# A change to a kernel

A Trainium2 kernel in raw Bass for eight cores. Each change is traced through the code before it is run; then its result is given, and at the end why.

## The inputs

From the reference program:

~~~python
kernel_name = 'mk_decoder_postln_d2_seqx_r8_44b737'
~~~

The reference program's inputs, by name, type and shape, before any split over the cores:

~~~text
x: float32 [32, 64, 256]
ctx_1024: float32 [32, 64, 128]
mask_BxS2_bf1: bool [32, 64]
L0_attn_Wq: float32 [256, 256]
L0_attn_Wk: float32 [16, 256]
L0_attn_Wv: float32 [16, 256]
L0_attn_Wo: float32 [256, 256]
L0_xattn_Wq: float32 [256, 2048]
L0_xattn_Wk: float32 [128, 2048]
L0_xattn_Wv: float32 [128, 2048]
L0_xattn_Wo: float32 [2048, 256]
L0_xattn_gq: float32 [128]
L0_xattn_gk: float32 [128]
L0_ffn_w_gate: int8 [256, 1024]
L0_ffn_w_up: int8 [256, 1024]
L0_ffn_w_down: int8 [1024, 256]
L0_ffn_s_gate: float32 [1024]
L0_ffn_s_up: float32 [1024]
L0_ffn_s_down: float32 [256]
L1_attn_Wq_c: float32 [256, 64]
L1_attn_Wq_up: float32 [64, 2048]
L1_attn_Wk: float32 [256, 128]
L1_attn_Wv: float32 [256, 128]
L1_attn_W_comp: float32 [4096, 128]
L1_attn_q_norm_w: float32 [128]
L1_attn_k_norm_w: float32 [128]
L1_attn_sink: float32 [16]
L1_attn_Wg: float32 [4, 512, 256]
L1_attn_Wo: float32 [1024, 256]
L1_xattn_Wq: float32 [256, 2048]
L1_xattn_Wk: float32 [128, 1024]
L1_xattn_Wv: float32 [128, 1024]
L1_xattn_Wo: float32 [2048, 256]
L1_ffn_wq_gate: int32 [704, 256]
L1_ffn_s_gate: float32 [704]
L1_ffn_wq_up: int32 [704, 256]
L1_ffn_s_up: float32 [704]
L1_ffn_wq_down: int32 [256, 704]
L1_ffn_s_down: float32 [256]
~~~

## The kernel

This version passes the check below. Parts that the changes do not touch are left out, as marked.

~~~python
from contextlib import ExitStack
import concourse.bass as bass
from concourse import mybir
F32 = mybir.dt.float32
BF16 = mybir.dt.bfloat16
F32R = mybir.dt.float32r
I32 = mybir.dt.int32
I8 = mybir.dt.int8
U8 = mybir.dt.uint8
ALU = mybir.AluOpType
ACT = mybir.ActivationFunctionType
AX = mybir.AxisListType
NCORES = 8
P = 128
B, T, D = 32, 64, 256
CB = B // NCORES
CN = CB * T
NT = CN // P
KD = D // P
H, HD = 16, 128
NP = H // 2
NU = H // 4
# ... lines 23 to 29 left out
FF1N = 704
FF1P = 6 * P
KEY_BANK = {("kt0", 2): 4, ("kt0", 3): 5, ("kt0", 6): 4, ("kt0", 7): 5}
def step_order():
# ... lines 34 to 40 stand in the diff
    behind = [("v1", 4, 0), ("va", 0), ("v1", 4, 1), ("v1", 5, 0), ("vt1", 3), ("v1", 5, 1)] + valued1(3)
    rest = [("k1", i) for i in range(4)] + [("q1", i) for i in range(NP)]
    steps, uses, at = early + late + rope + behind + rest, {}, {}
    fixed = dict(KEY_BANK)
    fixed.update((("w0", u, l), l) for u in range(NU) for l in both)
    fixed.update((("q0", i), i % 2) for i in range(NP))
# ... lines 47 to 49 left out
    fixed.update(zip(behind, (1, 0, 7, 1, 0, 7, 1, 0, 1, 7)))
    for n, name in enumerate(steps):
        b = fixed[name] if name in fixed else (0, 1, 7)[n % 3] if n < len(early) else n % 2
        uses[b] = uses.get(b, 0) + 1
# ... lines 54 to 59 stand in the diff
        self.eng, self.sem, self.n = eng, sem, 0
    def count(self, ins):
        ins.then_inc(self.sem, 1)
        self.n += 1
        return self.n
    def then(self, ins):
        self.eng.wait_ge(self.sem, self.count(ins))
def build(nc, a, out):
    ctx = ExitStack()
    step_no = {name: n for name, (n, _, _) in STEP_AT.items()}
    with ctx:
        def sb(name, shape, dt=F32):
            return ctx.enter_context(nc.sbuf_tensor(name, shape, dt))
        def sem(name):
            return ctx.enter_context(nc.semaphore(name))
# ... lines 75 to 95 left out
        X = sb("X", [P, NT, D])
        first = sb("first", [P, 800])
        early = sb("early", [P, 456])
        late = sb("late", [P, 828])
        Y = sb("Y", [P, NT, D])
        VT = sb("VT", [P, 2, 2 * CN])
        Eflat = sb("E", [P, 2 * 8 * W1])
        PT = sb("PT", [P, 1024])
# ... lines 104 to 123 left out
        bst = sb("bst", [P, NT, 6])
        mv = sb("mv", [P, NT, 2])
        std, rstd = sb("std", [P, NT]), sb("rstd", [P, NT])
        cks = sb("cks", [16, 4])
        eps = sb("eps", [P, 4])
        eps5, eps6, eps6b, minus128 = (eps[:, i:i + 1] for i in range(4))
        ps = ctx.enter_context(nc.psum_tensor("ps", [P, 8, 512], F32))
        XT, a0k_w, a0v_w = view(first, 0, KD, CN), view(first, 512, KD, P), view(first, 768, KD, 16)
        ident, causal, headmask, ctxT = view(early, 0, P), view(early, P, T), view(early, 192, 8), view(early, 200, CN)
# ... lines 133 to 146 left out
        VO = S3[:].rearrange("p (q b n) -> p q b n", b=CB, n=D)
# ... lines 148 to 152 left out
        wg_w, wo_w = view(S6, 0, H, D), view(S6, 4096, 8, D)
# ... lines 154 to 173 left out
        PTx = PT[:].rearrange("p (s q t m) -> p s q t m", s=2, q=2, t=NT)
# ... lines 175 to 178 left out
        x_hi, x_lo = (r[:, 0:KD * CN].rearrange("p (k n) -> p k n", k=KD) for r in (HI, LO))
        f1_raw = [f1_f32[:, 1408 * j:1408 * (j + 1)].rearrange("p (k n) -> p k n", n=FF1N) for j in range(2)]
        f1_parts = ((f1d, f1_f32[:, 2816:4096].rearrange("p (j n) -> p j n", n=D), slice(0, P), (slice(0, 5), slice(None))),
                    (f1d, f1_tail[0:64], slice(0, 64), (5, slice(None))),
                    (f1g, f1_raw[0], slice(0, P), (slice(None), slice(0, FF1N))),
                    (f1u, f1_raw[1], slice(0, P), (slice(None), slice(0, FF1N))))
        h_hi, h_lo = (r[:, KD * CN:2 * KD * CN].rearrange("p (k n) -> p k n", k=2) for r in (HI, LO))
        (d_x, d_first, d_early, d_a0, d_a0o, d_xv, d_xq, d_const, d_f0, d_l1, d_l1o, d_up, d_comp, d_x1, d_kw, d_x1q, d_f1, d_ck, d_out) = (
            sem("d_" + n) for n in ("x", "first", "early", "a0", "a0o", "xv", "xq", "const", "f0", "l1", "l1o", "up", "comp", "x1", "kw",
                                    "x1q", "f1", "ck", "out"))
        d_xk, d_xo = [sem(f"d_xk{i}") for i in range(2)], [sem(f"d_xo{i}") for i in range(2)]
        v_own, a_own, g_own = sem("v_own"), sem("a_own"), sem("g_own")
# ... lines 191 to 197 stand in the diff
            sem("a0_" + n) for n in ("w", "qmm", "kmm", "vmm", "q", "k", "vbd", "kbd"))
        k_sq, k_red, k_ln, k_rs, k_norm = (sem("k_" + n) for n in ("sq", "red", "ln", "rs", "norm"))
        q_sq, q_sum, r_ln, r_row, r_T, r_rq, r_scale = (sem(n) for n in ("q_sq", "q_sum", "r_ln", "r_row", "r_T", "r_rq", "r_scale"))
        rope_done, plain_done, rot_read = sem("rope_done"), sem("plain_done"), sem("rot_read")
        f0_cvt, f1_cvt, f1_hi, f1_int = (sem(n) for n in ("f0_cvt", "f1_cvt", "f1_hi", "f1_int"))
        q1_whi, q1_wlo, q1_xhi, q1_xlo = (sem("q1_" + n) for n in ("whi", "wlo", "xhi", "xlo"))
        g_mm, g_cp = sem("g_mm"), sem("g_cp")
        f_xhi, f_xlo, f_mm, f_silu, f_hid, f_hhi, f_hlo, f_down = (
            [sem(f"f{i}_{n}") for i in range(2)] for n in ("xhi", "xlo", "mm", "silu", "hid", "hhi", "hlo", "down"))
        (l_qcmm, l_qc, l_kmm, l_kcp, l_ckmm, l_cksum, l_ksq, l_ksum, l_kln, l_krs, l_keys, l_ckss, l_ckln, l_ckrs, l_ckv, l_ckT) = (
            sem("l_" + n) for n in ("qcmm", "qc", "kmm", "kcp", "ckmm", "cksum", "ksq", "ksum", "kln", "krs", "keys", "ckss", "ckln",
# ... lines 209 to 211 left out
        def unit(n, *more):
            U = Unit()
            U.s_done, U.s_free, U.exp, U.p_ready, U.t_done, U.pt_ready, U.o_done = (
                sem(f"{n}_{w}") for w in ("s_done", "s_free", "exp", "p_ready", "t_done", "pt_ready", "o_done"))
            return U, [sem(f"{n}_{w}") for w in more]
        U0, (U0.v_done, U0.ot_v) = unit("sa0", "v_done", "ot_v")
        U1, (U1.z_ready,) = unit("xa0", "z_ready")
        U3, (U3.tanh, U3.cz, U3.cexp, U3.v_done, U3.ot_a, U3.ot_v) = unit("sa1", "tanh", "cz", "cexp", "v_done", "ot_a", "ot_v")
        U4, _ = unit("xa1")
# ... lines 221 to 224 left out
        def bank(i, n=512):
            return ps[:, i, 0:n]
        def step_bank(*step):
            return STEP_AT[step][1]
        def wait_copied(eng, *step):
# ... lines 230 to 235 stand in the diff
        def _(sp):
            def load(dst, src, s):
                sp.dma_start(dst, src).then_inc(s, 16)
            load(first[:], a["first"], d_first)
# ... lines 240 to 245 left out
            for half in range(2):
                load(view(S1, 4096 + 2048 * half, 2048), a["x0_o"][:, 2048 * half:2048 * half + 2048], d_xo[half])
# ... lines 248 to 257 left out
            sp.wait_ge(y_done, 1)
            load(view(S6, 0, 6144), a["l1_o"], d_l1o)
            sp.wait_ge(step_mm, step_no["q0", NP - 1] + 1)
# ... lines 261 to 263 left out
            sp.wait_ge(y_done, 3)
# ... lines 265 to 268 left out
            sp.wait_ge(step_mm, step_no["v1", NP - 1, 1] + 1)
# ... lines 270 to 272 left out
            for n, t in enumerate((1, 0)):
                sp.wait_ge(ln_done, NT * 5 + n + 1)
                sp.dma_start(out[t], X[:, t, :]).then_inc(d_out, 16)
# ... lines 276 to 279 left out
        def _(g):
# ... lines 281 to 297 left out
            for i in range(8):
# ... lines 299 to 301 left out
                g.tensor_tensor(ksq[:, i, :], raw, raw, ALU.mult).then_inc(k_sq, 1)
# ... lines 303 to 307 left out
            for i in range(8):
                t, q = i % 2, i // 2
                raw = kraw[:, t, 4 * q:4 * q + 4, :]
                g.tensor_tensor(raw, raw, krs0[:, t, 4 * q:4 * q + 4].unsqueeze(2).broadcast_to([P, 4, HD]),
                                ALU.mult).then_inc(k_norm, 1)
            for c in range(NU):
                cut = slice(512 * c, 512 * c + 512)
                g.wait_ge(q1_whi, c + 1)
                g.tensor_tensor(x1q_lo[:, :, cut], x1q_w[:, :, cut], x1q_hi[:, :, cut].bitcast(F32), ALU.subtract).then_inc(q1_wlo, 1)
            for n, (w, src, p, at) in enumerate(f1_parts):
                g.wait_ge(f1_hi, n + 1)
                lo, hi = w[1][(p,) + at], w[0][(p,) + at].bitcast(F32)
                if n >= 2:
                    for k in range(KD):
                        g.tensor_tensor(lo[:, k], src[:, k], hi[:, k], ALU.subtract).then_inc(f1_cvt, 1)
                elif n == 0:
                    for k in range(0, 5, 2):
                        g.tensor_tensor(lo[:, k:min(k + 2, 5)], src[:, k:min(k + 2, 5)], hi[:, k:min(k + 2, 5)], ALU.subtract).then_inc(f1_cvt, 1)
                else:
                    g.tensor_tensor(lo, src, hi, ALU.subtract).then_inc(f1_cvt, 1)
            for w in f1g + f1u:
                g.tensor_scalar(w[:, :, FF1N:FF1P], ones[:].rearrange("p (k n) -> p k n", k=KD), 0.0, None, ALU.mult).then_inc(f1_cvt, 1)
            g.wait_ge(y_read, 7)
            g.tensor_tensor(Y[:, 0, :], Y[:, 0, :], X[:, 0, :], ALU.add).then_inc(y_sum, 1)
        @block.tensor
        def _(pe):
            mm = pe.matmul
            issued = []
            def step(*name):
                n = len(issued)
                assert STEPS[n] == name, (STEPS[n], name)
                issued.append(name)
                _, b, use = STEP_AT[name]
# ... lines 341 to 348 stand in the diff
                last.then_inc(xt_psum, 1)
            def cross_keys0(i):
                t, q = i % 2, i // 2
# ... lines 352 to 356 left out
                mm(bank(b), ctxT[:, t * P:(t + 1) * P], xk_w[:, q * 512:(q + 1) * 512], start=True, stop=True).then_inc(step_mm, 1)
            def cross_keysT0(i):
                b = step("kt0", i)
                pe.wait_ge(k_norm, 2 * (i // 2) + 2)
                for l in range(2):
                    for t in range(NT):
                        last = pe.transpose(ps[:, b, l * CN + t * P:l * CN + (t + 1) * P], kraw[:, t, 2 * i + l, :], ident)
                last.then_inc(step_mm, 1)
# ... lines 365 to 369 left out
            def values_out(vo, p, half, o_w, slot, shared):
                b = step(vo, p, half)
                wait_copied(pe, "vt" + vo[1], slot)
                for j in range(2):
                    for l in range(2):
                        s = 2 * half + j
                        x = VT[:, slot % 2, (p % 2 if shared else l) * CN + s * T:(p % 2 if shared else l) * CN + (s + 1) * T]
                        last = mm(ps[64 * l:64 * l + 64, b, j * D:(j + 1) * D], x, o_w[:, 2 * p + l, :], start=True, stop=True,
                                  skip_group_check=True)
                last.then_inc(step_mm, 1)
            def values0(i):
# ... lines 381 to 385 left out
                for l in range(2):
                    last = mm(ps[:, at, l * D:(l + 1) * D], xv_w[:, 2 * i + l, :], xo_w[:, 2 * i + l, :], start=True, stop=True,
                              skip_group_check=True)
# ... lines 389 to 396 left out
            def keys1(i):
                b = step("k1", i)
                for l in range(2):
                    last = mm(ps[:, b, l * CN:(l + 1) * CN], x1k_w[:, 2 * i + l, :], ctxT, start=True, stop=True, skip_group_check=True)
                last.then_inc(step_mm, 1)
            def queries(name, i, w, between=None):
                b = step(name, i)
                for l in range(2):
# ... lines 405 to 407 left out
                    for k in range(KD):
                        last = mm(ps[:, b, l * CN:(l + 1) * CN], w[:, k, h * HD:(h + 1) * HD], XT[:, k, :], start=k == 0, stop=k == 1,
                                  skip_group_check=True)
                last.then_inc(step_mm, 1)
            def square_sums(u):
                first, last_, b = ((0, 1, scale_bank(0)), (2, 3, scale_bank(1)))[u // 2]
                pe.wait_ge(q_sq, 2 * u + 2)
                for g in range(4):
                    last = mm(ps[32 * g:32 * g + 32, b, 0:CN], pick[:, 32 - u:64 - u], SQ[:, u % 2, g, :], start=u == first, stop=u == last_,
                              skip_group_check=True)
# ... lines 418 to 435 left out
            def score(U, u, b, w, keys, masked=False):
# ... lines 437 to 449 left out
                last.then_inc(U.s_done, 1)
            def turn_pairs(U, u):
                pe.wait_ge(U.p_ready, u + 1)
# ... lines 453 to 457 left out
                last.then_inc(U.t_done, 1)
            def weigh0(u):
                pe.wait_ge(U1.pt_ready, u + 1)
# ... lines 461 to 463 left out
                for t in range(NT):
                    for j in range(2):
                        for l in range(2):
                            rows = slice(64 * l, 64 * l + 64)
                            o = ps[:, at[l], :].rearrange("p (q t j m) -> p q t j m", q=2, t=NT, j=2)[:, :, t, j, :]
                            last = mm(o, ctxk[rows, 2 * t + j, :], PTx[rows, u % 2, :, t, j * T:(j + 1) * T], start=True, stop=True,
                                      skip_group_check=True)
                            if (t, j) == (1, 1):
                                last.then_inc(step_mm, 1)
            def project0(u):
                for l in range(2):
                    wait_copied(pe, "w0", u, l)
                if u == 0:
                    pe.wait_ge(y_read, 2)
                for l in range(2):
                    for q in range(2):
                        for t in range(NT):
                            last = mm(Yp[:, t, :], OTx[:, u % 2, l, q, t * P:(t + 1) * P], vo_w[:, 4 * u + 2 * q + l, :],
# ... lines 482 to 498 stand in the diff
            last.then_inc(a0_kmm, 1)
            for b in range(CB):
                for j in range(2):
                    for k in range(KD):
                        last = mm(ps[64 * j:64 * j + 64, 3, b * 32 + 16 * j:b * 32 + 16 * j + 16], XT[:, k, b * T:(b + 1) * T],
                                  a0v_w[:, k, :], start=k == 0, stop=k == 1, skip_group_check=True)
            last.then_inc(a0_vmm, 1)
            def score0(u):
# ... lines 507 to 512 left out
                if u >= 2:
                    pe.wait_ge(U0.s_free, u - 1)
# ... lines 515 to 518 left out
                last.then_inc(U0.s_done, 1)
# ... lines 520 to 522 left out
            for i in range(2):
                for k in range(KD):
                    last = mm(ps[:, 5, i * CN:(i + 1) * CN], a0q_w[:, k, i * P:(i + 1) * P], XT[:, k, :], start=k == 0, stop=k == 1,
                              skip_group_check=True)
# ... lines 527 to 535 left out
            def turn0(u):
                pe.wait_ge(U0.p_ready, u + 1)
                for m in range(4):
                    last = pe.transpose(ps[:, 3, m * P:(m + 1) * P], e0[:, u % 2, m * P:(m + 1) * P], ident)
                last.then_inc(U0.t_done, 1)
            def weigh0_self(u):
                t = u // 2
                pe.wait_ge(U0.pt_ready, u + 1)
                for m in range(4):
                    for j in range(2):
                        last = mm(ps[32 * m:32 * m + 32, 2, j * T:(j + 1) * T], v0bd[:, 2 * t + j, :], PT0[:, m * P + j * T:m * P + (j + 1) * T],
                                  start=True, stop=True, skip_group_check=True)
                last.then_inc(U0.v_done, 1)
            def project0_self(u):
                t, hf = divmod(u, 2)
# ... lines 551 to 556 stand in the diff
            turn0(0)
            values0(2)
            weigh0_self(0)
            score0(2)
# ... lines 561 to 563 left out
            weigh0_self(1)
            score0(3)
            values0(4)
            turn0(2)
            project0_self(1)
            values0(5)
            weigh0_self(2)
# ... lines 571 to 586 stand in the diff
                for i in (2 * u, 2 * u + 1):
                    wait_copied(pe, "kt0", i)
                    wait_copied(pe, "q0", i)
                if u >= 2:
                    pe.wait_ge(U1.s_free, u - 1)
# ... lines 592 to 599 stand in the diff
                    square_sums(i // 2 - 1)
                if i == 3:
                    score1(0)
                if i == 4:
# ... lines 604 to 629 left out
            def ffn(i, weights):
                L = (2, 5)[i]
# ... lines 632 to 636 left out
                for j in range(nj + 2):
# ... lines 638 to 648 left out
                    if j >= 2:
# ... lines 650 to 655 left out
                        for t, n in by_tile if i == 1 and q == nj - 1 else by_part:
# ... lines 657 to 659 left out
                            last = mm(Yp5[t] if i == 1 else Yp[:, t, :], h[0:m, q % 2, t * P:(t + 1) * P], w[2][0:m, q, :],
                                      start=n == 0 and q == 0 and (t == 0 or i == 1), stop=n == len(downs) - 1 and q == nj - 1,
                                      skip_group_check=True)
# ... lines 663 to 730 left out
            mm(ps[:, 2, 0:CN], ones[:], l1k, start=True, stop=True).then_inc(l_ksum, 1)
# ... lines 732 to 738 left out
            pe.transpose(ps[:, 2, CN:CN + 16], ckv, ident[0:16, 0:16]).then_inc(l_ckT, 1)
# ... lines 740 to 749 left out
            def group_product(u):
                pe.wait_ge(U3.ot_v, u + 1)
                pe.wait_ge(U3.ot_a, u + 1)
# ... lines 753 to 758 left out
                for half in range(KD):
                    for h in range(4):
                        last = mm(ps[:, 7, half * CN:(half + 1) * CN], wg_w[:, 4 * u + h, half * P:(half + 1) * P], OTu[:, u % 2, :, h, :],
                                  start=h == 0, stop=h == 3, skip_group_check=True)
                last.then_inc(g_mm, 1)
            def project(u):
# ... lines 765 to 775 stand in the diff
            values_out("v1", 5, 1, x1o_w, 2, True)
            for u in range(NU):
                pe.wait_ge(U3.p_ready, u + 1)
                for q in range(2):
                    for t in range(NT):
                        for l in range(2):
                            last = pe.transpose(ps[0:W1, 4 + q, (t * 2 + l) * P:(t * 2 + l + 1) * P], E[:, u % 2, (q * NT + t) * 2 + l, :], ident)
                last.then_inc(U3.t_done, 1)
# ... lines 784 to 788 left out
                pe.wait_ge(U3.pt_ready, u + 1)
# ... lines 790 to 794 left out
                for t in range(NT):
                    for j in range(2):
                        o = bank(t).rearrange("p (q l m) -> p q l m", q=2, l=2)[:, :, :, j * T:(j + 1) * T]
                        last = mm(o, vals[0:W1, 2 * t + j, :], PTl[0:W1, :, t, :, j * T:(j + 1) * T], start=True, stop=True,
                                  skip_group_check=True)
                last.then_inc(U3.v_done, 1)
                if u + 2 < NU:
                    score3(u + 2)
                if u >= 1:
                    project(u - 1)
# ... lines 805 to 813 stand in the diff
                for i in (2 * u, 2 * u + 1):
                    wait_copied(pe, "q1", i)
                if u >= 2:
                    pe.wait_ge(U4.s_free, u - 1)
                score(U4, u, 4 + u % 2, T, lambda h, s: kT1[:, h // 2, s * T:(s + 1) * T], masked=True)
            for i in range(NP):
# ... lines 820 to 824 left out
                for l in range(2):
                    h = 2 * i + l
                    for n, (w, x) in enumerate(((x1q_hi, x_hi), (x1q_lo, x_hi), (x1q_hi, x_lo))):
                        if x is x_lo and h == 0:
                            pe.wait_ge(q1_xlo, 1)
                        for k in range(KD):
                            last = mm(ps[:, b, l * CN:(l + 1) * CN], w[:, k, h * HD:(h + 1) * HD], x[:, k, :], start=n == 0 and k == 0,
                                      stop=n == 2 and k == 1, skip_group_check=True)
# ... lines 833 to 837 left out
                if i == 6:
                    turn_pairs(U4, 0)
                    score4(2)
            for u in range(1, NU):
# ... lines 842 to 852 stand in the diff
            assert len(issued) == len(STEPS)
        @block.scalar
        def _(act):
            act_ = act.activation
            def step_copy(dst, step):
                n, b, _ = STEP_AT[step]
                act.wait_ge(step_mm, n + 1)
                act_(dst, bank(b), ACT.Copy).then_inc(step_free[b], 1)
            def xt_copy(n):
# ... lines 862 to 871 stand in the diff
                act.wait_ge(q_sum, (NU // 2, NU)[n])
                act_(rrows[n], ps[:, scale_bank(n), 0:CN], ACT.Ln, scale=scale, bias=bias).then_inc(r_ln, 1)
                act.wait_ge(r_ln, n + 1)
                act_(rrows[n], rrows[n], ACT.Exp, scale=-0.5).then_inc(r_row, 1)
            def turned_scales():
# ... lines 877 to 879 left out
                act_(rq[:], rq[:], ACT.Ln, bias=eps6b).then_inc(r_ln, 1)
                act.wait_ge(r_ln, 3)
                act_(rq[:], rq[:], ACT.Exp, scale=-0.5).then_inc(r_scale, 1)
            act.preload_act_table_set("natural_log_exp_and_others")
            def exp0(u):
                act.wait_ge(U0.s_free, u + 1)
                act_(e0[:, u % 2, :], e0[:, u % 2, :], ACT.Exp, scale=0.25).then_inc(U0.exp, 1)
# ... lines 887 to 892 left out
            act_(q0T.rearrange("p a n -> p (a n)"), bank(5), ACT.Copy).then_inc(a0_q, 1)
# ... lines 894 to 899 left out
            def turned0(u):
                act.wait_ge(U0.t_done, u + 1)
                if u >= 1:
                    act.wait_ge(U0.v_done, u)
                act_(PT0, bank(3), ACT.Copy).then_inc(U0.pt_ready, 1)
# ... lines 905 to 915 left out
            act_(kss[:], kss[:], ACT.Ln, scale=1.0 / HD, bias=eps5).then_inc(k_ln, 1)
            act.wait_ge(k_ln, 1)
            act_(krs0[:], kss[:], ACT.Exp, scale=-0.5).then_inc(k_rs, 1)
            act.wait_ge(d_const, N_CONST)
            act_(gqk_c, gq_c, ACT.Copy, scale=gk_c).then_inc(gains, 1)
            act_(qkw_c, qw_c, ACT.Copy, scale=kw_c).then_inc(gains, 1)
# ... lines 922 to 924 left out
            turned0(3)
            def turned_keys(i):
                n, b, _ = STEP_AT["kt0", i]
# ... lines 928 to 936 stand in the diff
                wait_copied(act, "q0", i)
                if u >= 2:
                    act.wait_ge(q_sum, u - 1)
                act_(SQ[:, u % 2, 2 * half:2 * half + 2, :], qT[:, 2 * i:2 * i + 2, :], ACT.Square).then_inc(q_sq, 1)
            def exp_pairs(U, u):
                act.wait_ge(U.z_ready if U is U1 else U.s_free, u + 1)
                act_(E64[:, u % 2], E64[:, u % 2], ACT.Exp, scale=HD ** -0.5).then_inc(U.exp, 1)
            def turned_pairs(U, u):
                act.wait_ge(U.t_done, u + 1)
                if u >= 2 and U is U1:
                    act.wait_ge(step_mm, step_no["w0", u - 2, 1] + 1)
                elif u >= 2:
                    act.wait_ge(U.o_done, u - 1)
                act_(PTx[:, u % 2].rearrange("p q t m -> p (q t m)"), bank(2 + u % 2), ACT.Copy).then_inc(U.pt_ready, 1)
# ... lines 951 to 958 left out
            last_n, last_b, _ = STEP_AT["q0", NP - 1]
            act.wait_ge(step_mm, last_n + 1)
            act.wait_ge(q_sum, NU - 2)
            act_(SQ[:, 1, 2:4, :].rearrange("p h n -> p (h n)"), bank(last_b), ACT.Square).then_inc(q_sq, 1)
# ... lines 963 to 966 left out
            def weighed(u):
                if u >= 2:
                    act.wait_ge(U1.o_done, u - 1)
# ... lines 970 to 1019 left out
            def plain_copy(u):
                n, b, _ = STEP_AT["qn", u]
# ... lines 1022 to 1028 left out
            def turned_squares(u):
                _, b, _ = STEP_AT["qr", u]
# ... lines 1031 to 1054 left out
            def exp3(u, beside=None):
# ... lines 1056 to 1059 left out
                for q in range(2):
                    for l in range(2):
                        h = 4 * u + 2 * q + l
                        x = E[:, u % 2, 4 * q:4 * q + 4, 0:T].rearrange("p (t l) k -> p l t k", l=2)[:, l]
                        act_(x, x, ACT.Exp, scale=50.0, bias=sinkneg[:, h:h + 1]).then_inc(U3.exp, 1)
                if beside:
                    beside()
                act.wait_ge(U3.cz, u + 1)
                act_(cb[:, u % 2], cb[:, u % 2], ACT.Exp).then_inc(U3.cexp, 1)
# ... lines 1069 to 1074 left out
            for u in range(NU):
                act.wait_ge(U3.t_done, u + 1)
                if u >= 1:
                    act.wait_ge(U3.v_done, u)
                act_(PT[0:W1, :].rearrange("p (q m) -> p q m", q=2), ps[0:W1, 4:6, :], ACT.Copy).then_inc(U3.pt_ready, 1)
# ... lines 1080 to 1083 left out
                act.wait_ge(U3.v_done, u + 1)
                if u >= 2:
                    act.wait_ge(U3.o_done, u - 1)
                act_(OTu[:, u % 2, 1].rearrange("p h m -> p (h m)"), bank(1), ACT.Copy).then_inc(U3.ot_a, 1)
                if u + 2 < NU:
                    exp3(u + 2)
                if u == 0:
                    act.wait_ge(d_x1q, 16)
                    act.wait_ge(rope_done, NP)
                    act.wait_ge(d_ck, 16 * CB)
                cut = slice(512 * u, 512 * u + 512)
                act_(x1q_hi[:, :, cut], x1q_w[:, :, cut], ACT.Copy).then_inc(q1_whi, 1)
                if u == 2:
                    act.wait_ge(d_f1, 32)
                for c in ((), (), (0, 1), (2, 3))[u]:
                    part = f1_f32[:, 1024 * c:1024 * c + 1024]
# ... lines 1100 to 1111 stand in the diff
                w, src, p, at = f1_parts[n]
                act_(w[0][(p,) + at], src, ACT.Copy).then_inc(f1_hi, 1)
            for i in range(NP):
                step_copy(qT[:, 2 * i:2 * i + 2, :].rearrange("p h n -> p (h n)"), ("q1", i))
                if i in (1, 2):
                    ffn1_high(i - 1)
                if i in (3, 5):
                    exp_pairs(U4, i // 2 - 1)
                if i == 6:
                    turned_pairs(U4, 0)
            for u in range(NU):
                if u >= 1:
                    turned_pairs(U4, u)
# ... lines 1125 to 1142 stand in the diff
                else:
                    tt(Y[:], Yp, scale_row.unsqueeze(1).broadcast_to([P, NT, D]), ALU.mult).then_inc(y_read, 1)
                v.wait_ge(y_read, L + 2)
                if scale_row is not None:
                    order.then(tt(Y[:], Y[:], X[:], ALU.add))
                for t in range(NT):
                    stats = v.bn_stats(bst[:, t, :], Y[:, t, :])
                order.then(stats)
# ... lines 1151 to 1162 stand in the diff
                v.wait_ge(step_mm, step_no[step] + 1)
                return step_bank(*step)
            def values_copy(vo, p, half):
                b = step_wait((vo, p, half))
                v.tensor_copy(VO[:, p, 2 * half:2 * half + 2, :].rearrange("p b n -> p (b n)"), bank(b)).then_inc(step_free[b], 1)
            v.memset(minus128, -128.0)
            v.memset(eps5, 1e-5).then_inc(y_read, 1)
# ... lines 1170 to 1172 left out
            order.then(v.tensor_copy(identb[:], ident))
            v.tensor_copy(causalb[:], causal.unsqueeze(1).broadcast_to([P, 8, T])).then_inc(const_v, 1)
            v.wait_ge(a0_kmm, 1)
            v.tensor_copy(k0T, bank(2, CN)).then_inc(a0_k, 1)
# ... lines 1177 to 1184 left out
            def raw_keys(i):
                t, q = i % 2, i // 2
                b = step_wait(("k0", i))
                v.tensor_copy(kraw[:, t, 4 * q:4 * q + 4, :].rearrange("p h n -> p (h n)"), bank(b)).then_inc(step_free[b], 1)
            def key_sums(i):
                t, q = i % 2, i // 2
                v.wait_ge(k_sq, i + 1)
                red(kss[:, t, 4 * q:4 * q + 4], ksq[:, i, :].rearrange("p (h n) -> p h n", n=HD), AX.X, ALU.add).then_inc(k_red, 1)
            def front0(u):
                e = e0[:, u % 2, :].rearrange("p (h k) -> p h k", k=T)
                s = bank(4 + u % 2).rearrange("p (h k) -> p h k", k=T)
                v.wait_ge(U0.s_done, u + 1)
                if u >= 1:
                    v.wait_ge(U0.s_free, u)
                order.then(red(mx[:], s, AX.X, ALU.max))
                if u >= 2:
                    v.wait_ge(U0.t_done, u - 1)
                tt(e, s, over(mx[:], T), ALU.subtract).then_inc(U0.s_free, 1)
# ... lines 1203 to 1217 left out
            def divide0(u):
                e = e0[:, u % 2, :].rearrange("p (h k) -> p h k", k=T)
                v.wait_ge(U0.exp, u + 1)
                order.then(red(sm[:], e, AX.X, ALU.add))
                order.then(v.reciprocal(rs[:], sm[:]))
                tt(e, e, over(rs[:], T), ALU.mult).then_inc(U0.p_ready, 1)
# ... lines 1224 to 1228 left out
            tt(a0q_w[:, 0:KD, :], a0q_w[:, 0:KD, :], a0q_w[:, KD:2 * KD, :], ALU.add).then_inc(a0_w, 1)
# ... lines 1230 to 1238 left out
            def weighed0(u):
                v.wait_ge(U0.v_done, u + 1)
                if u >= 2:
                    v.wait_ge(U0.o_done, u - 1)
                v.tensor_copy(OT0[:, u % 2, :], bank(2, P)).then_inc(U0.ot_v, 1)
# ... lines 1244 to 1248 left out
            key_sums(6)
            divide0(2)
            weighed0(1)
            front0(3)
# ... lines 1253 to 1268 stand in the diff
                if u >= 1:
                    v.wait_ge(U.s_free, u)
                order.then(red(mx[:], s, AX.X, ALU.max))
                if beside:
                    beside()
                if u >= 2:
                    v.wait_ge(U.t_done, u - 1)
                return tt(e, s, over(mx[:], T), ALU.subtract)
            def softmax_scale(U, u):
                v.wait_ge(U.s_free, u + 1)
                tt(E64[:, u % 2], E64[:, u % 2], over(rq[:, u, :], T), ALU.mult).then_inc(U.z_ready, 1)
            def softmax_divide(U, u, masked=False):
                e = E64[:, u % 2]
                v.wait_ge(U.exp, u + 1)
# ... lines 1283 to 1287 left out
                tt(e, e, over(rs[:], T), ALU.mult).then_inc(U.p_ready, 1)
# ... lines 1289 to 1298 left out
            def turned_sums():
                v.wait_ge(r_T, 3)
                for t in range(NT):
                    parts = ps[:, scale_bank(2), t * P:(t + 1) * P].rearrange("p (i l q r) -> p r q l i", i=2, l=2, q=2)[:, 0:NU]
                    added = red(rq[:].rearrange("p u (q t l) -> p u q t l", q=2, t=NT)[:, :, :, t, :], parts, AX.X, ALU.add)
                    if t == 0:
                        order.then(added)
                added.then_inc(r_rq, 1)
                v.wait_ge(r_scale, 1)
# ... lines 1308 to 1315 stand in the diff
                    sinks()
                if i in (3, 4):
                    softmax_max(U1, i - 3).then_inc(U1.s_free, 1)
# ... lines 1319 to 1326 left out
            softmax_max(U1, 3, beside=lambda: query_scales(1)).then_inc(U1.s_free, 1)
# ... lines 1328 to 1333 left out
            def ffn(i, su, xt_no):
# ... lines 1335 to 1337 left out
                tt(x_lo.rearrange("p k n -> p (k n)"), bank(7), x_hi.rearrange("p k n -> p (k n)").bitcast(F32),
                   ALU.subtract).then_inc(f_xlo[i], 1)
                for j in range(nj + 1):
                    if j < nj:
                        m = sizes[j]
                        v.wait_ge(f_silu[i], j + 1)
                        v.scalar_tensor_tensor(out=silu_b[0:m, j % 2, :], in0=ps[0:m, 4 + j % 2, 0:CN], scalar=su[0:m, j:j + 1],
                                               in1=silu_b[0:m, j % 2, :], op0=ALU.mult, op1=ALU.mult).then_inc(f_hid[i], 1)
                    if j >= 1:
                        m = sizes[j - 1]
                        v.wait_ge(f_hhi[i], j)
                        tt(h_lo[0:m, (j - 1) % 2, :], silu_b[0:m, (j - 1) % 2, :], h_hi[0:m, (j - 1) % 2, :].bitcast(F32),
                           ALU.subtract).then_inc(f_hlo[i], 1)
# ... lines 1351 to 1379 left out
            for g in range(1, 4):
                add = tt(ckt, ckt, ps[32 * g:32 * g + 16, 5, 0:HD], ALU.add)
# ... lines 1382 to 1422 left out
            def back3(u):
# ... lines 1424 to 1427 left out
                v.wait_ge(U3.cexp, u + 1)
                csummed = order.count(red(csum[:], c, AX.X, ALU.add))
                v.wait_ge(v_own, summed)
                added = order.count(tt(sm[:], sm[:], sinkexp8[:, u, :], ALU.add))
                v.wait_ge(v_own, csummed)
                cinverse = order.count(v.reciprocal(cinv[:], csum[:]))
                v.wait_ge(v_own, added)
                inverse = order.count(v.reciprocal(rs[:], sm[:]))
                v.wait_ge(v_own, cinverse)
                tt(e[:, :, T:W1], c[:, :, 0:NB], over(cinv[:], NB), ALU.mult)
                v.wait_ge(v_own, inverse)
                tt(sw, sw, over(rs[:], T), ALU.mult).then_inc(U3.p_ready, 1)
            def group_copy(u):
                v.wait_ge(g_mm, u + 1)
                if u >= 2:
                    v.wait_ge(U3.o_done, u - 1)
                v.tensor_copy(VT[:, u % 2, :], bank(7)).then_inc(g_cp, 1)
# ... lines 1445 to 1463 left out
                    front3(u + 2)
                    compressed3(u + 2)
            group_copy(NU - 1)
# ... lines 1467 to 1473 stand in the diff
                softmax_max(U4, u).then_inc(U4.s_free, 1)
            for u in range(2):
                softmax_divide(U4, u, masked=True)
# ... lines 1477 to 1498 stand in the diff
    pos = np.arange(T, dtype=f)
    tok = np.arange(P) % T
    key = np.arange(T)
# ... lines 1502 to 1504 left out
    part = np.arange(D) % 16
# ... lines 1506 to 1590 left out
~~~

## The check

Each version is built for the chip and then run in the instruction-level simulator with its race detector on. The run must end, and the outputs must be finite and agree with the reference within bounds. A version can fail by a data race, a semaphore race, a deadlock, NaN or inf, wrong values, a read of memory that it has not written, or a refusal by the build. The simulator fills memory that was never written with NaN and refuses most reads of bytes that still belong to an earlier tile.

## Change 1, to the kernel above

~~~diff
--- before.py
+++ after.py
@@ -34,7 +34,7 @@
     both = (0, 1)
     early = [("k0", i) for i in range(8)] + [("va0", i) for i in range(8)] + [("kt0", 0), ("kt0", 1)]
     turned1, valued1 = (lambda g: [("vt1", g)]), (lambda g: [("v1", p, j) for p in (2 * g, 2 * g + 1) for j in both])
-    late = [("kt0", i) for i in range(2, 7)] + [("q0", 0), ("kt0", 7)] + [("q0", i) for i in range(1, NP)]
+    late = [("kt0", i) for i in range(2, 6)] + [("q0", 0), ("kt0", 6), ("q0", 1), ("kt0", 7)] + [("q0", i) for i in range(2, NP)]
     weighed = lambda u: [("w0", u, l) for l in both]
     late += weighed(0) + turned1(0) + weighed(1) + turned1(1) + weighed(2) + weighed(3) + valued1(0) + turned1(2) + valued1(1)
     rope = [(name, u) for u in range(NU) for name in ("qr", "qp", "qn")]
@@ -54,6 +54,8 @@
         at[name] = (n, b, uses[b])
     return steps, at
 STEPS, STEP_AT = step_order()
+BY_TILE = (0, 3, 4, 5)
+NORMS = [sum(NT if n in BY_TILE else 1 for n in range(L)) for L in range(6)]
 LAST_V1 = {b: max((n for n in STEPS if n[0] == "v1" and STEP_AT[n][1] == b), key=STEPS.index) for b in (0, 1, 7)}
 class Order:
     def __init__(self, eng, sem):
@@ -191,7 +193,8 @@
         d_ctxk, gains = sem("d_ctxk"), sem("gains")
         const_v, const_g, const_a = sem("const_v"), sem("const_g"), sem("const_a")
         step_mm, step_free = sem("step_mm"), {b: sem(f"step_free{b}") for b in (0, 1, 3, 4, 5, 7)}
-        y_sum = sem("y_sum")
+        y_sum, y0_read = sem("y_sum"), sem("y0_read")
+        y3_done, y4_done = sem("y3_done"), sem("y4_done")
         xt_psum, xt_ready = sem("xt_psum"), sem("xt_ready")
         y_done, y_read, ln_var, ln_log, ln_std, ln_done = (sem(n) for n in ("y_done", "y_read", "ln_var", "ln_log", "ln_std", "ln_done"))
         a0_w, a0_qmm, a0_kmm, a0_vmm, a0_q, a0_k, a0_vbd, a0_kbd = (
@@ -230,6 +233,7 @@
             _, b, use = STEP_AT[step]
             eng.wait_ge(step_free[b], use)
         Yp = ps[:, 6, :].rearrange("p (t n) -> p t n", n=D)
+        Y3p, Y4p = ps[:, 2, 0:D], ps[:, 0, 0:D]
         Yp5 = [ps[:, 6, 0:D], ps[:, 1, 0:D]]
         block = ctx.enter_context(nc.Block())
         @block.sync
@@ -341,8 +345,10 @@
                 if use >= 2:
                     pe.wait_ge(step_free[b], use - 1)
                 return b
-            def transposes(L):
+            def transposes(L, between=None):
                 for t in range(NT):
+                    if t == 1 and between:
+                        between()
                     pe.wait_ge(ln_done, NT * (L - 1) + t + 1)
                     for k in range(KD):
                         last = pe.transpose(ps[:, 7, k * CN + t * P:k * CN + (t + 1) * P], X[:, t, k * P:(k + 1) * P], ident)
@@ -482,17 +488,27 @@
                                       start=u == 0 and l == 0 and q == 0 and t == 0, stop=u == NU - 1 and l == 1 and q == 1,
                                       skip_group_check=True)
                 last.then_inc(y_done if u == NU - 1 else U1.o_done, 1)
-            def weigh_pairs(U, L, u):
-                pe.wait_ge(U.pt_ready, u + 1)
+            def weigh4(u):
+                pe.wait_ge(U4.pt_ready, u + 1)
                 if u == 0:
-                    pe.wait_ge(y_read, L + 1)
+                    pe.wait_ge(y_read, 5)
                 for q in range(2):
                     for t in range(NT):
                         for j in range(2):
                             last = mm(ps[64 * j:64 * j + 64, 6, t * D:(t + 1) * D], PTx[:, u % 2, q, t, j * T:(j + 1) * T],
-                                      VO[:, 2 * u + q, 2 * t + j, :], start=u == 0 and q == 0 and t == 0, stop=u == NU - 1 and q == 1,
+                                      VO[:, 2 * u + q, 2 * t + j, :], start=u == 0 and q == 0 and t == 0, stop=u == 1 and q == 1 and t == 1,
                                       skip_group_check=True)
-                last.then_inc(y_done if u == NU - 1 else U.o_done, 1)
+                last.then_inc(U4.o_done, 1)
+            def weigh4_last():
+                for t in range(NT):
+                    for u in (2, 3):
+                        pe.wait_ge(U4.pt_ready, u + 1)
+                        for q in range(2):
+                            for j in range(2):
+                                rows = slice(64 * j, 64 * j + 64)
+                                last = mm((Yp[rows, 0, :], Y4p[rows])[t], PTx[:, u % 2, q, t, j * T:(j + 1) * T], VO[:, 2 * u + q, 2 * t + j, :],
+                                          start=t == 1 and u == 2 and q == 0, stop=u == 3 and q == 1, skip_group_check=True)
+                    last.then_inc((y4_done, y_done)[t], 1)
             pe.wait_ge(d_first, 16)
             for k in range(KD):
                 last = mm(ps[:, 2, 0:CN], a0k_w[:, k, :], XT[:, k, :], start=k == 0, stop=k == 1)
@@ -551,6 +567,8 @@
                 pe.wait_ge(U0.ot_v, u + 1)
                 if u == 0:
                     pe.wait_ge(d_a0o, 16)
+                if u == 2:
+                    pe.wait_ge(y0_read, 1)
                 last = mm(Yp[:, t, :], OT0[:, u % 2, :], a0o_w[:, hf, :], start=u == 0, stop=hf == 1, skip_group_check=True)
                 last.then_inc(y_done if u == 3 else U0.o_done, 1)
             pe.wait_ge(a0_vbd, 1)
@@ -571,16 +589,16 @@
             values0(6)
             values0(7)
             turn0(3)
+            cross_keysT0(0)
+            weigh0_self(3)
             project0_self(2)
-            weigh0_self(3)
-            for i in range(2):
-                cross_keysT0(i)
+            cross_keysT0(1)
             project0_self(3)
-            for i in range(2, 6):
+            for i in range(2, 4):
                 cross_keysT0(i)
             wait_copied(pe, *max((n for n in STEPS[:STEPS.index(("q0", 0))] if step_bank(*n) == 7), key=STEPS.index))
-            transposes(1)
-            cross_keysT0(6)
+            transposes(1, lambda: cross_keysT0(4))
+            cross_keysT0(5)
             pe.wait_ge(xt_ready, 1)
             pe.wait_ge(d_xq, 16)
             def score1(u):
@@ -592,8 +610,8 @@
                 score(U1, u, 4 + u % 2, T, lambda h, s: kT0[:, h, s * T:(s + 1) * T])
             for i in range(NP):
                 queries("q0", i, xq_w, (lambda: query_scales(0)) if i == 5 else None)
-                if i == 0:
-                    cross_keysT0(7)
+                if i < 2:
+                    cross_keysT0(6 + i)
                 if i == 1:
                     pe.wait_ge(const_g, 3)
                 if i >= 2 and i % 2 == 0:
@@ -765,11 +783,18 @@
                 pe.wait_ge(g_cp, u + 1)
                 if u == 0:
                     pe.wait_ge(y_read, 4)
+                if u == NU - 1:
+                    for t in range(NT):
+                        for half in range(KD):
+                            last = mm((Yp[:, 0, :], Y3p)[t], VT[:, u % 2, half * CN + t * P:half * CN + (t + 1) * P],
+                                      wo_w[:, KD * u + half, :], start=t == 1 and half == 0, stop=half == KD - 1, skip_group_check=True)
+                        last.then_inc((y3_done, y_done)[t], 1)
+                    return
                 for half in range(KD):
                     for t in range(NT):
                         last = mm(Yp[:, t, :], VT[:, u % 2, half * CN + t * P:half * CN + (t + 1) * P], wo_w[:, KD * u + half, :],
-                                  start=u == 0 and half == 0 and t == 0, stop=u == NU - 1 and half == KD - 1, skip_group_check=True)
-                last.then_inc(y_done if u == NU - 1 else U3.o_done, 1)
+                                  start=u == 0 and half == 0 and t == 0, stop=u == NU - 2 and half == KD - 1 and t == 1, skip_group_check=True)
+                last.then_inc(U3.o_done, 1)
             values_out("v1", 4, 1, x1o_w, 2, True)
             values_out("v1", 5, 0, x1o_w, 2, True)
             turned1(3)
@@ -805,9 +830,10 @@
             group_product(NU - 1)
             keys1(0)
             project(NU - 1)
-            for i in range(1, 4):
+            for i in range(1, 3):
                 keys1(i)
             transposes(4)
+            keys1(3)
             def score4(u):
                 if u == 0:
                     wait_copied(pe, "k1", 3)
@@ -842,11 +868,13 @@
                 turn_pairs(U4, u)
                 if u == 1:
                     score4(3)
-                weigh_pairs(U4, 4, u - 1)
-            weigh_pairs(U4, 4, NU - 1)
-            for _ in range(3):
-                mm(bank(0), ident, VO[:, 0, 0:2, :].rearrange("p b n -> p (b n)"), start=True, stop=True)
-            transposes(5)
+                if u < 3:
+                    weigh4(u - 1)
+            weigh4_last()
+            def unread(n):
+                for _ in range(n):
+                    mm(bank(1), ident, VO[:, 0, 0:2, :].rearrange("p b n -> p (b n)"), start=True, stop=True)
+            transposes(5, lambda: unread(1))
             pe.wait_ge(f1_hi, 4)
             pe.wait_ge(f1_cvt, 12)
             ffn(1, [(f1g[s], f1u[s], f1d[s]) for s in range(2)])
@@ -862,10 +890,15 @@
                 act.wait_ge(xt_psum, n)
                 act_(XT.rearrange("p k n -> p (k n)"), bank(7), ACT.Copy).then_inc(xt_ready, 1)
             def ln_rstd(L):
-                act.wait_ge(ln_var, L + 1)
+                act.wait_ge(ln_var, NORMS[L] + 1)
                 act_(std[:], mv[:, :, 1], ACT.Ln, bias=eps5).then_inc(ln_log, 1)
-                act.wait_ge(ln_log, L + 1)
+                act.wait_ge(ln_log, NORMS[L] + 1)
                 act_(rstd[:], std[:], ACT.Exp, scale=-0.5).then_inc(ln_std, 1)
+            def ln_tile(L, n, t):
+                act.wait_ge(ln_var, NORMS[L] + n + 1)
+                act_(std[:, t:t + 1], mv[:, t, 1:2], ACT.Ln, bias=eps5).then_inc(ln_log, 1)
+                act.wait_ge(ln_log, NORMS[L] + n + 1)
+                act_(rstd[:, t:t + 1], std[:, t:t + 1], ACT.Exp, scale=-0.5).then_inc(ln_std, 1)
             def values_copy(vo, p, half):
                 step_copy(VO[:, p, 2 * half:2 * half + 2, :].rearrange("p b n -> p (b n)"), (vo, p, half))
             def q_scales(n, scale, bias):
@@ -928,9 +961,11 @@
                 act.wait_ge(step_mm, n + 1)
                 act_(kT0[:, 2 * i:2 * i + 2, :].rearrange("p h n -> p (h n)"), bank(b), ACT.Copy, scale=gqk_c).then_inc(step_free[b], 1)
             act.wait_ge(gains, 2)
-            for i in (0, 1, 2, 4):
+            ln_tile(0, 0, 0)
+            for i in (0, 1, 2):
                 turned_keys(i)
-            ln_rstd(0)
+            ln_tile(0, 1, 1)
+            turned_keys(4)
             xt_copy(1)
             def squares(i):
                 u, half = divmod(i, 2)
@@ -1100,12 +1135,15 @@
                     act_(part, part.bitcast(I32), ACT.Identity, bias=minus128).then_inc(f1_int, 1)
             act_(f1_tail[0:64], f1_tail[0:64].bitcast(I32), ACT.Identity, bias=minus128[0:64]).then_inc(f1_int, 1)
             act.preload_act_table_set("natural_log_exp_and_others")
-            for k in (0, 2, 3):
+            def turned_keys1(k):
                 step_copy(kT1[:, 2 * k:2 * k + 2, :].rearrange("p h n -> p (h n)"), ("k1", k))
-                if k == 0:
-                    ln_rstd(3)
+            turned_keys1(0)
+            for t in range(NT):
+                ln_tile(3, t, t)
+            turned_keys1(2)
             act.wait_ge(xt_psum, 4)
             act_(x_hi.rearrange("p k n -> p (k n)"), bank(7), ACT.Copy).then_inc(q1_xhi, 1)
+            turned_keys1(3)
             def ffn1_high(n):
                 if n == 0:
                     act.wait_ge(f1_int, 5)
@@ -1125,18 +1163,16 @@
                 if u + 2 < NU:
                     exp_pairs(U4, u + 2)
                     ffn1_high(u + 2)
-            ln_rstd(4)
+            for t in range(NT):
+                ln_tile(4, t, t)
             ffn(1, sg1, 5, 5)
             for n, t in enumerate((1, 0)):
-                act.wait_ge(ln_var, 6 + n)
-                act_(std[:, t:t + 1], mv[:, t, 1:2], ACT.Ln, bias=eps5).then_inc(ln_log, 1)
-                act.wait_ge(ln_log, 6 + n)
-                act_(rstd[:, t:t + 1], std[:, t:t + 1], ACT.Exp, scale=-0.5).then_inc(ln_std, 1)
+                ln_tile(5, n, t)
         @block.vector
         def _(v):
             order = Order(v, v_own)
             tt, ts_, red = v.tensor_tensor, v.tensor_scalar, v.tensor_reduce
-            def layer_norm(L, scale_row=None, beside=None):
+            def layer_norm(L, scale_row=None):
                 v.wait_ge(y_done, L + 1)
                 if scale_row is None:
                     tt(Y[:], Yp, X[:], ALU.add).then_inc(y_read, 1)
@@ -1151,12 +1187,32 @@
                 for t in range(NT):
                     aggregate = v.bn_aggr(mv[:, t, :], bst[:, t, :])
                 aggregate.then_inc(ln_var, 1)
-                if beside:
-                    beside()
-                v.wait_ge(ln_std, L + 1)
+                v.wait_ge(ln_std, NORMS[L] + 1)
                 for t in range(NT):
                     ts_(X[:, t, :], Y[:, t, :], mv[:, t, 0:1], rstd[:, t:t + 1], ALU.subtract, ALU.mult).then_inc(ln_done, 1)
                 v.wait_ge(ln_done, NT * (L + 1))
+            def tile_stats(t):
+                order.then(v.bn_stats(bst[:, t, :], Y[:, t, :]))
+                v.bn_aggr(mv[:, t, :], bst[:, t, :]).then_inc(ln_var, 1)
+            def tile_norm(L, n, t):
+                v.wait_ge(ln_std, NORMS[L] + n + 1)
+                ts_(X[:, t, :], Y[:, t, :], mv[:, t, 0:1], rstd[:, t:t + 1], ALU.subtract, ALU.mult).then_inc(ln_done, 1)
+                v.wait_ge(ln_done, NT * L + n + 1)
+            def last_tile_apart(L, done, apart):
+                v.wait_ge(done, 1)
+                order.then(tt(Y[:, 0, :], Yp[:, 0, :], X[:, 0, :], ALU.add))
+                partly = order.count(tt(Y[:, 1, :], Yp[:, 1, :], X[:, 1, :], ALU.add))
+                tile_stats(0)
+                if L == 4:
+                    tile_norm(L, 0, 0)
+                v.wait_ge(y_done, L + 1)
+                v.wait_ge(v_own, partly)
+                tt(Y[:, 1, :], apart, Y[:, 1, :], ALU.add).then_inc(y_read, 1)
+                v.wait_ge(y_read, L + 2)
+                tile_stats(1)
+                if L == 3:
+                    tile_norm(L, 0, 0)
+                tile_norm(L, 1, 1)
             def over(x, n):
                 return x.unsqueeze(2).broadcast_to([P, 8, n])
             def step_wait(step):
@@ -1253,16 +1309,24 @@
             key_sums(7)
             divide0(3)
             weighed0(2)
+            v.wait_ge(d_x, 16)
+            tt(Y[:, 0, :], Yp[:, 0, :], X[:, 0, :], ALU.add).then_inc(y0_read, 1)
+            v.wait_ge(y0_read, 1)
+            tile_stats(0)
             weighed0(3)
+            tile_norm(0, 0, 0)
             v.wait_ge(gains, 2)
             def turned_keys(i):
                 b = step_wait(("kt0", i))
                 v.tensor_scalar(kT0[:, 2 * i:2 * i + 2, :].rearrange("p h n -> p (h n)"), bank(b), gqk_c, None,
                                 ALU.mult).then_inc(step_free[b], 1)
-            v.wait_ge(d_x, 16)
-            layer_norm(0, beside=lambda: turned_keys(3))
+            v.wait_ge(y_done, 1)
+            tt(Y[:, 1, :], Yp[:, 1, :], X[:, 1, :], ALU.add).then_inc(y_read, 1)
+            v.wait_ge(y_read, 2)
+            tile_stats(1)
+            tile_norm(0, 1, 1)
+            turned_keys(3)
             turned_keys(5)
-            turned_keys(6)
             def softmax_max(U, u, beside=None):
                 e, s = E64[:, u % 2], bank(4 + u % 2).rearrange("p (g k) -> p g k", k=T)
                 v.wait_ge(U.s_done, u + 1)
@@ -1308,8 +1372,8 @@
             for i in range(NP - 1):
                 b = step_wait(("q0", i))
                 v.tensor_copy(qT[:, 2 * i:2 * i + 2, :].rearrange("p h n -> p (h n)"), bank(b)).then_inc(step_free[b], 1)
-                if i == 0:
-                    turned_keys(7)
+                if i < 2:
+                    turned_keys(6 + i)
                 if i == 0:
                     masks()
                 if i == 1:
@@ -1467,7 +1531,8 @@
             def second_keys():
                 b = step_wait(("k1", 1))
                 v.tensor_copy(kT1[:, 2:4, :].rearrange("p h n -> p (h n)"), bank(b)).then_inc(step_free[b], 1)
-            layer_norm(3, beside=second_keys)
+            last_tile_apart(3, y3_done, Y3p)
+            second_keys()
             v.wait_ge(q1_xhi, 1)
             tt(x_lo.rearrange("p k n -> p (k n)"), bank(7), x_hi.rearrange("p k n -> p (k n)").bitcast(F32), ALU.subtract).then_inc(q1_xlo, 1)
             for u in range(2):
@@ -1477,22 +1542,18 @@
             for u in range(2, NU):
                 softmax_max(U4, u).then_inc(U4.s_free, 1)
                 softmax_divide(U4, u, masked=True)
-            layer_norm(4)
+            last_tile_apart(4, y4_done, Y4p)
             ffn(1, su1, 5)
-            def statistics5(t):
-                order.then(v.bn_stats(bst[:, t, :], Y[:, t, :]))
-                v.bn_aggr(mv[:, t, :], bst[:, t, :]).then_inc(ln_var, 1)
             v.wait_ge(y_done, 6)
             tt(Y[:, 0, :], Yp5[0], sd1, ALU.mult).then_inc(y_read, 1)
             v.wait_ge(y_done, 7)
             order.then(tt(Y[:, 1, :], Yp5[1], sd1, ALU.mult))
             order.then(tt(Y[:, 1, :], Y[:, 1, :], X[:, 1, :], ALU.add))
-            statistics5(1)
+            tile_stats(1)
             v.wait_ge(y_sum, 1)
-            statistics5(0)
+            tile_stats(0)
             for n, t in enumerate((1, 0)):
-                v.wait_ge(ln_std, 6 + n)
-                ts_(X[:, t, :], Y[:, t, :], mv[:, t, 0:1], rstd[:, t:t + 1], ALU.subtract, ALU.mult).then_inc(ln_done, 1)
+                tile_norm(5, n, t)
 def tables():
     import numpy as np
     f = np.float32
~~~

### Trace

1. Hunks in order.
   - `late` reordered: `kt0` 6 and 7 move behind `q0` 0 and `q0` 1.
   - `BY_TILE`, `NORMS` added; semaphores `y0_read`, `y3_done`, `y4_done`; views `Y3p` (bank 2), `Y4p` (bank 0).
   - `transposes` gains `between`.
   - `weigh_pairs` becomes `weigh4` and `weigh4_last` (banks 6, 0).
   - `project0_self(2)` waits for `y0_read`; the PE order around `weigh0_self(3)`, `project0_self(2)` and `cross_keysT0` changes.
   - `project(3)` is split over banks 6 and 2; `keys1(3)` moves behind `transposes(4)`; `unread` writes bank 1.
   - ScalarE: `ln_tile`, reordered key copies. VectorE: `tile_stats`, `tile_norm`, `last_tile_apart`, layer 0 by tile, key copies 6 and 7 in the query loop.

2. Norm counts. `NORMS` = 0, 2, 3, 4, 6, 8. `ln_var` increments per layer are 2, 1, 1, 2, 2, 2, so layer 1 waits for 3, layer 2 for 4, layer 3 for 5 and 6, layer 4 for 7 and 8, layer 5 for 9 and 10. `ln_log` and `ln_std` follow the same numbers. `ln_done` gets two per layer, and `NT * L + n + 1` matches. `y_read` starts at 1 (the `eps5` memset) and gains one per layer, so `y_read, L + 2` holds and GpSimd's `y_read, 7` is still layer 5's first multiply. All agree.

3. Step order. PE issues `kt0` 2, 3, then 4 inside `transposes(1)`, 5, then `q0` 0, `kt0` 6, `q0` 1, `kt0` 7. That is exactly the new `late`. Banks: `kt0` 4 is n=20, bank 0; `kt0` 5 is n=21, bank 1; 6 and 7 are fixed to banks 4 and 5. The list length is unchanged, so later parities stay. The assert on `STEPS[n] == name` holds for these.

4. Can `score1(0)` overwrite bank 4 before `kt0` 6 is copied? It waits for `q0` 1 copied, and VectorE copies `q0` 0, then `kt0` 6, then `q0` 1 in a FIFO queue. `score1(1)` on bank 5 waits for `q0` 2, behind the copy of `kt0` 7. Closed. The bank of `scale_bank` is in left-out lines.

5. Layer 0, tile 0 read. `tt(Y[:, 0, :], Yp[:, 0, :], X[:, 0, :], ALU.add).then_inc(y0_read, 1)` follows `weighed0(2)`, whose own `o_done` wait is only 1. Is `project0_self(1)` finished? `weighed0(2)` also waits for `U0.v_done` 3, which `weigh0_self(2)` raises, and PE issues `project0_self(1)` before it. The Trainium skill's TensorE page says matmuls complete in program order, so the tile is complete. The write of tile 1 into bank 6 waits for `y0_read`. Closed.

6. The reordered PE lines: `turn0(3)`, `cross_keysT0(0)`, `weigh0_self(3)`, `project0_self(2)`. `weigh0_self(u)` always writes one place:
   `last = mm(ps[32 * m:32 * m + 32, 2, j * T:(j + 1) * T], v0bd[...], PT0[...]`, that is bank 2, columns 0 to 127, all partitions, for every u. VectorE reads the same place in `v.tensor_copy(OT0[:, u % 2, :], bank(2, P)).then_inc(U0.ot_v, 1)`. There is no second slot.
   So `weigh0_self(3)` must follow the read in `weighed0(2)`, which raises `ot_v` to 3. Before the change, `project0_self(2)` stood ahead of `weigh0_self(3)` and its `pe.wait_ge(U0.ot_v, u + 1)` = 3 gave that order. Now that wait comes after. Does anything else stand in for it?

7. The waits PE meets before `weigh0_self(3)`, tested one by one.
   - Its own `pe.wait_ge(U0.pt_ready, u + 1)` = 4. ScalarE's `turned0(3)` raises it after `t_done` 4 and `v_done` 3. `v_done` 3 says `weigh0_self(2)` wrote bank 2, not that VectorE has read it.
   - `t_done` 4 comes from `turn0(3)`, which waits for `p_ready` 4 from `divide0(3)`. VectorE's order is `key_sums(7)`, `divide0(3)`, `weighed0(2)`: the read is issued after the increment.
   - `cross_keysT0(0)` waits for `k_norm` 2, from GpSimd scaling by `krs0`, made by ScalarE's `k_rs` exponential from the `kss` sums. `key_sums(7)` precedes `weighed0(2)` too.
   - Its `step` wait is for bank 1's previous use, `va0` 5 (n=13). On VectorE nothing printed between `weighed0(2)` and `weighed0(3)` copies a value step, so that copy is earlier on VectorE or on ScalarE.
   - `ot_v` 2, waited for in `project0_self(1)`, covers only the read of u=1.
   ScalarE's three lines before `turned0(3)` and a few GpSimd lines before the `k_norm` loop are left out; no printed line there waits for `ot_v`.

8. By hand: `weigh0_self(2)` completes, `v_done` = 3. VectorE may be in `divide0(3)` or just starting the copy in `weighed0(2)`; ScalarE may at the same time pass `turned0(3)` once `p_ready` and `t_done` are 4. Then `pt_ready` = 4 frees PE to write bank 2 with u=3 while VectorE still owes or runs the copy of u=2. A PE write and a VectorE read of the same bytes have no order. The Trainium skill's PSUM page says a TensorE write beside a VectorE read in one bank and quadrant is a collision with wrong data. The actual times may separate them, but the missing edge stays on every schedule.

9. Deadlock around here: ScalarE's `ln_tile(0, 0, 0)` needs `ln_var` 1, which VectorE gives before `weighed0(3)`; `turned_keys(2)` needs `kt0` 2 after `project0_self(3)`, which needs `ot_v` 4 and `y0_read`. VectorE's `tile_norm(0, 0, 0)` needs only `ln_std` 1. No cycle.

10. Layer 3. `project(3)` adds tile 0 to bank 6 and starts tile 1 in bank 2, where `start` clears only that bank's bits. The sum is `Yp[:, 1]` plus `Y3p`. `y_read` 5 comes after `v_own` reached `partly`, so both banks are read. `turn_pairs(U4, 0)` waits for `p_ready` 1, issued later on VectorE. `score3`'s banks are left out. `second_keys` follows `last_tile_apart(3)`, which needs `transposes(4)` for nothing; no cycle. Whether `x_hi` shares bytes with `x1k_w` is in left-out lines.

11. Layer 4. `weigh4_last` writes bank 0 without its own copy wait, but `score4(3)` has already waited for `q1` 6 and 7 copied. `unread(1)` writes bank 1 after the same waits, and FFN 1 later starts that bank afresh. PE reads of `VO` come before `xt_psum`. These close.

12. Weighing. Counts, banks and the split layers hold where printed. The one fault is `weigh0_self(3)` moved ahead of the only wait for `ot_v` 3, leaving the bank 2 write unordered against the read in `weighed0(2)`. It needs no unlucky schedule for a race detector and comes early, before any output. Wrong values would follow only if the times overlap. The forecast is a data race; the doubt is an unseen wait in ScalarE's or GpSimd's left-out lines.

Verdict before the run: it fails with a data race (chance of passing: 10 in 100).

### Result

The version failed with a data race.

~~~text
PsumBankConflict: PSUM bank conflict (core 0): PE WRITE(ps) and the earlier DVE READ(ps) both use PSUM bank 2, partitions 0-31, and nothing orders them: the earlier instruction is DVE instruction #47 and engine PE is only synchronized with DVE instructions through #46.
Prior Instruction I-2194 : DVE TensorCopy wait:S[sa0_o_done]>=1 out=[dt.float32@PT_set+512:[[1024, 128], [1, 128]]] in=[dt.float32@ps_set+1024:[[4096, 128], [1, 128]]]  update:S[sa0_ot_v]++1
Current Instruction I-320 :  PE Matmult wait:S[sa0_pt_ready]>=4 out=[dt.float32@ps_set+1024:[[4096, 32], [1, 64]]] in=[dt.float32@PT_set:[[1024, 128], [1, 64]], dt.float32@S6_set+2880:[[6144, 128], [1, 32]]] start_tensor_calc=True stop_tensor_calc=True tile_size=(128, 32) tile_position=(0, 0) 
~~~

## Trying a fix

Steps 6 to 8 found it: I-2194 (DVE #47, waiting for sa0_o_done >= 1) is the copy in weighed0(2), and I-320 (sa0_pt_ready >= 4) opens weigh0_self(3) in bank 2. PE knows DVE only through #46; weigh0_self(3) needs ot_v 3.

~~~diff
--- before.py
+++ after.py
@@ -558,4 +558,6 @@
                 t = u // 2
                 pe.wait_ge(U0.pt_ready, u + 1)
+                if u == 3:
+                    pe.wait_ge(U0.ot_v, 3)
                 for m in range(4):
                     for j in range(2):
~~~

The wait puts the bank 2 write behind the copy of u=2, and keeps the new order. weighed0(2) needs only v_done 3 and o_done 1, both raised earlier on PE, so no cycle arises and no count changes. The earlier turns wait as before. The remaining risk is a second fault hidden so far: keys1(3) behind transposes(4) may share bytes with x_hi in left-out lines, and the split layers 3 and 4 have not yet run. Chance of passing: 82 in 100.

The patched version passed the check.

The run confirms that the wait closes the race and that no second fault shows in the check; the patched version was not run on a chip. The patch cures the fault and orders no more than it needs. It gives up only the overlap of the u=3 write with the copy of u=2, which was the race. The moved calls stay where change 1 put them. No other printed line shows the same slip.

## Why change 1 failed

A write that reuses a place must be ordered after the last read of what it held; `weigh0_self(u)` writes the same place for every u, so each write must follow the copy of the one before. The rule comes from code and message. Before change 1, `project0_self(2)` stood ahead of `weigh0_self(3)`, and its `pe.wait_ge(U0.ot_v, u + 1)` gave that order. A chip could be harmed: the collision that step 8 names can occur there. If the write for u=3 finished before the copy began, the copy would take the values of u=3 for those of u=2. How the two fall in time was not run.

The trace in hindsight. Steps 6 to 8 decided it: the bank, the bytes and the pair hold. Three wordings are false, and none changes the verdict. Step 7: `ot_v` 2 "covers only the read of u=1"; it covers the reads for u=0 and u=1. Step 9: `tile_norm(0, 0, 0)` "needs only `ln_std` 1"; it also waits for `ln_done` 1, which it raises itself. Step 12: wrong values "would follow only if the times overlap"; they would also follow, with no overlap, if the write for u=3 came wholly before the copy of u=2, a case that step 8 allows when VectorE still owes the copy. Step 7 left a doubt about ScalarE and GpSimd lines not printed, and its list of waits passes over the calls `values0(6)` and `values0(7)`, whose first lines are not printed; the message settles that no edge hid in any of them. Step 4 (`scale_bank`) and step 10 (`score3`'s banks, the bytes of `x1k_w`) rested on left-out lines; the patched version's pass shows that the check finds no fault there.

To carry over. When a change moves an instruction that rewrites a buffer ahead of another call on the same engine, list the waits inside that call and check whether one of them ordered the rewrite after the last read of the old contents. If so, something else, such as another wait, must now give that order.
